# A change to a kernel

A Trainium2 kernel in raw Bass. Each change is traced through the code before it is run; then its result is given, and at the end why.

## The inputs

From the reference program:

~~~python
kernel_name = 'mk_adj_resnorm_d2_adj_r2_01cb90'
~~~

The reference program's inputs, by name, type and shape:

~~~text
x: float32 [128, 128, 128]
adj: float32 [128, 128]
L0_gnn_W1: float32 [256, 128]
L0_gnn_b1: float32 [256]
L0_gnn_g1: float32 [256]
L0_gnn_be1: float32 [256]
L0_gnn_W2: float32 [128, 256]
L0_gnn_b2: float32 [128]
L0_gnn_g2: float32 [128]
L0_gnn_be2: float32 [128]
L1_gnn_Wg0: float32 [128, 128]
L1_gnn_bg0: float32 [128]
L1_gnn_Wg1: float32 [128, 128]
L1_gnn_bg1: float32 [128]
L1_gnn_Wih: float32 [4, 512, 128]
L1_gnn_Whh: float32 [4, 512, 128]
L1_gnn_bih: float32 [4, 512]
L1_gnn_bhh: float32 [4, 512]
~~~

## The kernel

This version passes the check below. Parts that the changes do not touch are left out, as marked.

~~~python
from contextlib import ExitStack
from dataclasses import dataclass
import numpy as np
import concourse.bass as bass
from concourse import mybir
ALU = mybir.AluOpType
ACT = mybir.ActivationFunctionType
AX_X = mybir.AxisListType.X
F32 = mybir.dt.float32
F16 = mybir.dt.float16
P = 128
BANK = 512
CB = BANK // P
GB = 2 * CB
EPS = 1e-5
W_SCALE = 16.0
AGG_SCALE = 16.0
I, F, G, O = range(4)
T_TILE = 16
@dataclass(frozen=True)
class Unit:
    p: int
# ... lines 23 to 25 left out
    def first(self):
        return self.s == 0
    @property
    def last(self):
        return self.s == self.p - 1
    @property
    def kept(self):
        return self.p == 4 and self.last
    @property
    def windows(self):
        return min(CB, P // self.p - CB * self.tile)
    @property
    def cols(self):
        return BANK if self.p == 1 else self.windows * P
    @property
    def gates(self):
        return (G, I, O) if self.first else (G, I, F, O)
    @property
    def blocked(self):
        return self.p == 1 and self.tile >= N_GROUPED
    def times(self):
        t0 = self.p * CB * self.tile + self.s
        return slice(t0, t0 + self.p * (self.windows - 1) + 1, self.p)
def sources(u):
    if u.p == 2:
        return [Unit(1, N_GROUPED + (8 * u.tile + 7) // 32, 0)]
    if u.p == 3:
        return [Unit(2, k, 1) for k in range(12 * u.tile // 8, min(12 * u.tile + 11, 125) // 8 + 1)]
    if u.p == 4:
        return [Unit(2, k, 1) for k in (2 * u.tile, 2 * u.tile + 1)] + [
            Unit(3, k, 2) for k in range(16 * u.tile // 12, min((16 * u.tile + 15) // 12, 10) + 1)]
    return []
N_EARLY, N_GROUPED = 2 * 16, 28
LATE = """
# ... lines 60 to 70 left out
def late_units():
    order = [Unit(*(int(k) for k in word.split("."))) for word in LATE.split()]
    done = {Unit(1, n, 0) for n in range(N_EARLY)}
    for u in order:
        needs = sources(u) + ([Unit(u.p, u.tile, u.s - 1)] if not u.first else
                              [Unit(u.p, u.tile - CELLS[u.p], u.p - 1)] if u.tile >= CELLS[u.p] else [])
        assert all(v in done for v in needs)
        done.add(u)
    assert len(done) == N_EARLY + 16 * 2 + 11 * 3 + 8 * 4
    return order
CELLS = {2: 3, 3: 3, 4: 4}
FILLS = [()] + [(2 * g, 2 * g + 1) for g in range(13)] + [(26,), (27,)]
UNITS = [Unit(1, n, 0) for n in range(N_EARLY)] + late_units()
NUMBER = {u: n for n, u in enumerate(UNITS)}
GATE0 = [sum(len(u.gates) for u in UNITS[:n]) for n in range(len(UNITS) + 1)]
PART0 = [sum(not u.first for u in UNITS[:n]) for n in range(len(UNITS) + 1)]
HALVES0 = [sum(not u.kept for u in UNITS[:n]) for n in range(len(UNITS) + 1)]
EARLY_RING, LATE_RING = 3, 6
def needs_before(n):
    u = UNITS[n]
    return UNITS[n - 1] in sources(u) or (not u.first and UNITS[n - 1] == Unit(u.p, u.tile, u.s - 1))
def halves_through(n):
    return HALVES0[n + 1]
def gate_bank(q):
    return q % EARLY_RING if q < GATE0[N_GROUPED] else (q - GATE0[N_GROUPED]) % LATE_RING
def gate_before(q):
    first = GATE0[N_GROUPED]
    if q < first + EARLY_RING:
        return q - EARLY_RING
    return q - LATE_RING if q >= first + LATE_RING else -1
LN_PIECES = [(0, 0, 4), (0, 4, 8)] + [(g, 0, 8) for g in range(1, 16)]
N_SCALARE = 3
def pieces_through(g):
    return g + 2
def ln_slots():
    turns, adds, moments = {}, {}, {}
    end = len(UNITS) - 1
    def put(table, n, piece):
        table.setdefault(min(n, end), []).append(piece)
    fixed = {}
# ... lines 111 to 124 left out
    for at, piece in sorted(places):
        put(turns, at, piece)
        put(adds, at + 1, piece)
        if piece[1] >= 2:
            put(moments, at + 1, (piece[0], 0 if piece[1] == 2 else 3))
    return turns, adds, moments
TURNS, ADDS, MOMENTS = ln_slots()
def in_order(table):
    return [piece for n in sorted(table) for piece in table[n]]
TURN_ORDER, ADD_ORDER, MOMENT_ORDER = (in_order(t) for t in (TURNS, ADDS, MOMENTS))
TAIL = MOMENTS[len(UNITS) - 1]
N_TAIL = len(TAIL)
N_POOLED = len(MOMENT_ORDER) - N_TAIL
assert TURN_ORDER == ADD_ORDER
def moment_rows(piece):
    return range(0, 3) if piece[1] == 0 else range(3, 4)
def resnorm_gnn_kernel(nc, x, adj, W1, b1, g1, be1, W2, b2, g2, be2,
                       Wg0, bg0, Wg1, bg1, Wih, Whh, bih, bhh, out):
    B = x.shape[0]
    H1 = W1.shape[0] // P
    CHUNKS = B // CB
    GROUPS = B // GB
    GCOLS = GB * P
    PERIODS = Wih.shape[0]
    NG = 4 * PERIODS
    TILES = P // T_TILE
    assert x.shape[1:] == (P, P) and H1 == 2 and B == P and GROUPS == 16 and PERIODS == 4
    x_rows = x.rearrange("b n d -> n b d")
    x1_dram = nc.dram_tensor("x1_scratch", [B, P, P], F32, kind="Internal").ap()
    x1_rows = x1_dram.rearrange("b n d -> n b d")
    with ExitStack() as ctx:
        def sb(name, shape, dt=F32):
            return ctx.enter_context(nc.sbuf_tensor(name, shape, dt))
        def sem(name):
            return ctx.enter_context(nc.semaphore(name))
        ident = sb("ident", [P, P])
# ... lines 161 to 194 left out
        x1_tile = [half.rearrange("p k (t n) -> p (k t) n", n=P) for half in
                   [ring[:, 2 * k:2 * k + 2, :] for k in range(3)] + [slots[:, 10 + 2 * k:12 + 2 * k, :] for k in range(3)]]
        X1_RING = len(x1_tile)
        def z_slot(g):
            return slots[:, g, :].rearrange("p (b n) -> p b n", b=GB)
        def gnn16(g):
            return slots[:, g, :].bitcast(F16).rearrange("p (s h n) -> p s h n", s=2, h=2)
# ... lines 202 to 208 left out
        acts = work[:, 0:8, :].rearrange("p (k g) n -> p k g n", k=2)
        relu1 = [ring[:, k, :].rearrange("p (h n) -> p h n", h=H1) for k in (4, 5)] + \
            [work[:, k:k + H1, :] for k in (0, H1)]
        RELUS = 4
        LEAD = 3
        RELU_ORDER = [(c, 0) for c in range(LEAD)] + [(c, 1) for c in range(LEAD)] + \
# ... lines 215 to 223 left out
        N_CONSTS = 8
        W_JOBS = (2 * NG - 4) // 4
        U1_BIAS_AT = 8
        W_BANK = (6, 7, 0, 1, 0, 1, 2)
        W_FIRST = 4
        W_LO_AT = [2 + 2 * job for job in range(W_FIRST)]
        W_LOAD_AT = [6 + 2 * job for job in range(W_JOBS)]
# ... lines 231 to 233 left out
        end_stats = sb("end_stats", [P, 2, 4, CB, 6])
        end_mv = sb("end_mv", [P, TILES, 5, 4 * CB])
        ps = ctx.enter_context(nc.psum_tensor("ps", [P, 8, BANK], F32))
        OUT = (2, 3, 4, 5)
        U0, Z, H0, U1, GNN = (3, 4), (5, 6), (7, 3), (4, 5), (6, 7)
        TURN = 6
        N_BLOCKED_GROUP = GROUPS - 2
# ... lines 241 to 258 left out
                             "ln_offset", "x1_ready"))
        u0_summed, u0_copied = sem("u0_summed"), sem("u0_copied")
        h0_summed, h0_copied = sem("h0_summed"), sem("h0_copied")
        u1_summed, u1_copied = sem("u1_summed"), sem("u1_copied")
        gnn_summed, gnn_hi_done, gnn_lo_done = sem("gnn_summed"), sem("gnn_hi_done"), sem("gnn_lo_done")
        gate_summed, gate_done, cell_part, cell_done, tanh_done, hid_done, hi_done, lo_done = (
            sem(n) for n in ("gate_summed", "gate_done", "cell_part", "cell_done", "tanh_done", "hid_done",
                             "hi_done", "lo_done"))
        x1_loaded = [sem(f"x1_loaded{k}") for k in range(X1_RING)]
        h_turned, end_added, end_stats_done, end_step, end_var, end_rstd, end_scaled, tail_scaled = (
            sem(n) for n in ("h_turned", "end_added", "end_stats_done", "end_step", "end_var", "end_rstd",
                             "end_scaled", "tail_scaled"))
        out_written = [sem(f"out_written{k}") for k in range(X1_RING)]
        def split_weights(job):
            if job < PERIODS:
                return wih[:, :, job * BANK:(job + 1) * BANK]
            return whh[:, :, (job - PERIODS) * BANK:(job - PERIODS + 1) * BANK]
        def wait(eng, semaphore, count):
            if not isinstance(count, int) or count > 0:
                eng.wait_ge(semaphore, count)
        def columns(buffer, u):
            if u.blocked:
                return buffer[:, 0:BANK].rearrange("k (q t b) -> k t q b", q=4, b=CB)
            if u.p == 1:
                return buffer[:, 0:BANK].rearrange("k (t b) -> k t b", b=CB)
            return buffer[:, 0:u.cols].rearrange("k (w b) -> k w b", b=B)
        def gate_columns(buffer, u):
            if u.blocked:
                return buffer[:, 0:BANK].rearrange("k (g h n) -> k g h n", g=2, h=2)
            return columns(buffer, u)
        def unit_input(u, part):
            if u.blocked:
                n0 = (u.tile - N_GROUPED) * P
                return last_gnn16[:, :, part, :, n0:n0 + P]
            if u.p == 1:
                return gnn16(u.tile // 2)[:, part, u.tile % 2, :].rearrange("k (t b) -> k t b", b=CB)
            return hist[:, part, u.times(), :]
        def unit_output(u, part):
            if u.blocked:
                t0 = 32 * (u.tile - N_GROUPED)
                return hist[:, part, t0:t0 + 32, B - 4 * CB:B].rearrange("k t (q b) -> k t q b", b=CB)
            if u.p == 1:
                return hist[:, part, :, u.tile * CB:(u.tile + 1) * CB]
            if u.last:
                return hist[:, part, u.times(), :]
            return columns(hid_bufs[u.p, u.tile % CELLS[u.p]][:, part, :], u)
        def unit_cell(n):
            u = UNITS[n]
            if u.p == 1:
                return acts[:, n % 2, G, :]
            return cell_bufs[u.p, u.tile % CELLS[u.p]][:, 0:u.cols]
        block = ctx.enter_context(nc.Block())
        @block.sync
        def _(sp):
            sp.dma_start(adj_n[:], adj).then_inc(ld_adj, 16)
            def load_x(c, slot):
                wait(sp, agg_summed, c - 3)
                sp.dma_start(x_in[:, slot, :].rearrange("p (b d) -> p b d", b=CB),
                             x_rows[:, c * CB:(c + 1) * CB, :]).then_inc(x_loaded[slot], 16)
            sp.dma_start(w12_rows[:, 0:2, :], W1.rearrange("(j p) d -> p j d", p=P)).then_inc(ld_w12, 16)
            sp.dma_start(w12_rows[:, 2:4, :].rearrange("p j d -> p (j d)"), W2).then_inc(ld_w12, 16)
            for c in range(4):
                load_x(c, c)
            sp.wait_ge(consts_done, 1)
            for row, v in ((VB1, b1), (VG1, g1), (VBE1, be1), (VB2, b2), (VG2, g2), (VBE2, be2), (VBG0, bg0)):
                sp.dma_start(vec_rows[row:row + v.shape[0] // P, :],
                             v.rearrange("(r p) -> r p", p=P)).then_inc(ld_vec, 16)
            for row, v in ((VIH, bih), (VHH, bhh)):
                sp.dma_start(vec_rows[row:row + NG, :],
                             v.rearrange("a (r p) -> (a r) p", p=P)).then_inc(ld_vec, 16)
            sp.dma_start(bg1_rows, bg1.rearrange("(a n) -> a n", a=1).broadcast_to([P, P])).then_inc(ld_bg, 16)
            sp.dma_start(wg0_sb[:], Wg0).then_inc(ld_wg, 16)
            sp.dma_start(wg1_sb[:], Wg1).then_inc(ld_wg, 16)
            def load_weights(job):
                rows = Wih[job] if job < PERIODS else Whh[job - PERIODS + 1]
                sp.dma_start(lstm_rows[:, 4 * job:4 * job + 4, :], rows.rearrange("(g p) d -> p g d", p=P))\
                    .then_inc(ld_lstm[job], 16)
# ... lines 336 to 339 left out
            def load_residual(g):
                sp.dma_start(res[g % 4], x_rows[:, g * GB:(g + 1) * GB, :]).then_inc(res_loaded[g % 4], 16)
            def spill(g):
                sp.wait_ge(x1_ready, pieces_through(g))
                sp.dma_start(x1_rows[:, g * GB:(g + 1) * GB, :], res[g % 4]).then_inc(x1_spilled[g % 4], 16)
            sp.wait_ge(chan_summed, H1 * CHUNKS)
            for g in range(4):
                load_residual(g)
            for g in range(GROUPS):
                spill(g)
                if 2 <= g < GROUPS - 2:
                    sp.wait_ge(x1_spilled[(g - 2) % 4], 16 * ((g - 2) // 4 + 1))
                    sp.wait_ge(u0_summed, 2 * (g - 1))
                    load_residual(g + 2)
            def load_x1(tile):
                sp.dma_start(x1_tile[tile % X1_RING], x1_dram[:, tile * T_TILE:(tile + 1) * T_TILE, :])\
                    .then_inc(x1_loaded[tile % X1_RING], 16)
            for k in range(4):
                sp.wait_ge(x1_spilled[k], 16 * (GROUPS // 4))
            sp.wait_ge(gnn_summed, 2 * GROUPS)
            sp.wait_ge(gate_done, GATE0[N_EARLY])
            for tile in range(X1_RING):
                load_x1(tile)
            for n, piece in enumerate(MOMENT_ORDER):
                if n < N_POOLED:
                    sp.wait_ge(end_scaled, n + 1)
                else:
                    sp.wait_ge(tail_scaled, n - N_POOLED + 1)
                tile, rows = piece[0], slice(moment_rows(piece).start, moment_rows(piece).stop)
                sp.dma_start(
                    out[:, tile * T_TILE:(tile + 1) * T_TILE, :].rearrange(
                        "b (m r) d -> b m r d", r=4)[:, :, rows, :],
                    x1_tile[tile % X1_RING].rearrange("p (m r) d -> p m r d", r=4)[:, :, rows, :])\
                    .then_inc(out_written[tile % X1_RING], 16)
                if piece[1] == 3 and tile + X1_RING < TILES:
                    sp.wait_ge(out_written[tile % X1_RING], 32 * (tile // X1_RING + 1))
                    load_x1(tile + X1_RING)
            for k in range(X1_RING):
                sp.wait_ge(out_written[k], 32 * len(range(k, TILES, X1_RING)))
        @block.gpsimd
        def _(pool):
            nc.gpsimd.memset(vec_rows, 0.0).then_inc(consts_done, 1)
            nc.gpsimd.memset(ident[:], 0.0).then_inc(consts_done, 1)
            nc.gpsimd.memset(ident16[:], 0.0).then_inc(consts_done, 1)
            nc.gpsimd.memset(ones[:], 1.0).then_inc(consts_done, 1)
            nc.gpsimd.memset(minus_half[:], -0.5).then_inc(consts_done, 1)
            nc.gpsimd.memset(small[:], 0.0).then_inc(consts_done, 1)
            pool.wait_ge(consts_done, 6)
            for m in (ident, ident16):
                nc.gpsimd.affine_select(out=m[:], in_=m[:], compare_op=ALU.not_equal, fill=1.0, base=0,
                                        pattern=[[-1, P]], channel_multiplier=1).then_inc(consts_done, 1)
            pool.wait_ge(prep_dve, DEG_STEP)
            nc.gpsimd.tensor_tensor(small[:, 4:5], small[:, 3:4], minus_half[:, 0:1], ALU.pow)\
                .then_inc(dinv_done, 1)
            for k in range(H1 + 1):
                rstd = bn_rstd[:, k:k + 1]
                pool.wait_ge(bn_moments, k + 1)
                nc.gpsimd.tensor_tensor(rstd, mean_var[:, k, 1:2], minus_half[:, 0:1], ALU.pow).then_inc(bn_rstd_done, 1)
            for n, (g, b0, b1) in enumerate(LN_PIECES):
                mv = ln_mv[:, g % 2, :, :]
                pool.wait_ge(ln_var, n + 1)
                nc.gpsimd.tensor_tensor(mv[:, 4, b0:b1], mv[:, 3, b0:b1], minus_half[:, 0:b1 - b0], ALU.pow)\
                    .then_inc(ln_rstd, 1)
                pool.wait_ge(ln_step, 4 * (n + 1))
                pool.wait_ge(ln_rstd, n + 1)
                if n < N_SCALARE:
                    nc.gpsimd.tensor_tensor(mv[:, 2, b0:b1], mv[:, 1, b0:b1], mv[:, 4, b0:b1], ALU.mult)\
                        .then_inc(ln_offset, 1)
                    continue
                if n == N_SCALARE:
                    pool.wait_ge(x1_ready, n)
                for b in range(GB):
                    row = res[g % 4][:, b, :]
                    last = nc.gpsimd.tensor_scalar(row, row, mv[:, 1, b:b + 1], mv[:, 4, b:b + 1],
                                                   ALU.subtract, ALU.mult)
                last.then_inc(x1_ready, 1)
            for n, piece in enumerate(MOMENT_ORDER):
                tile, rows = piece[0], moment_rows(piece)
                cols = slice(rows.start * CB, rows.stop * CB)
                mv = end_mv[:, tile, :, :]
                pool.wait_ge(end_var, n + 1)
                nc.gpsimd.tensor_tensor(mv[:, 4, cols], mv[:, 3, cols], minus_half[:, 0:CB * len(rows)], ALU.pow)\
                    .then_inc(end_rstd, 1)
                if n >= N_POOLED:
                    continue
                pool.wait_ge(end_step, 4 * (n + 1))
                pool.wait_ge(end_rstd, n + 1)
                for r in rows:
                    for m in range(CB):
                        row = x1_tile[tile % X1_RING][:, 4 * m + r, :]
                        k = r * CB + m
                        last = nc.gpsimd.tensor_scalar(row, row, mv[:, 1, k:k + 1], mv[:, 4, k:k + 1],
                                                       ALU.subtract, ALU.mult)
                last.then_inc(end_scaled, 1)
        @block.tensor
        def _(pe):
            def keep_busy(bank, times):
                for _ in range(times):
                    nc.tensor.matmul(ps[:, bank, 0:P], ones[:], ones[:], start=True, stop=True)
# ... lines 439 to 441 left out
            pe.wait_ge(ld_adj, 16)
            nc.tensor.transpose(ps[:, 0, 0:P], adj_n[:], ident[:]).then_inc(prep_pe, 1)
            keep_busy(3, 2)
            pe.wait_ge(ld_w12, 32)
# ... lines 446 to 449 left out
            pe.wait_ge(prep_dve, SCALED_STEP)
            nc.tensor.transpose(ps[:, 4, 0:P], tmp_pp[:], ident[:]).then_inc(prep_pe, 1)
            def aggregate(c):
                pe.wait_ge(x_loaded[c % 4], 16 * (c // 4 + 1))
                wait(pe, agg_lo_done, c - 1)
                for b in range(CB):
                    last = nc.tensor.matmul(ps[:, c % 2, b * P:(b + 1) * P], x_in[:, c % 4, b * P:(b + 1) * P],
                                            ahatT[:], start=True, stop=True)
                last.then_inc(agg_summed, 1)
            def low(c, h):
                pe.wait_ge(agg_lo_done, c + 1)
                nc.tensor.matmul(ps[:, 2 + 2 * (c % 2) + h, :], w1T[:, 0, h * P:(h + 1) * P], aggT[:, c % 2, 1, :],
                                 start=False, stop=True).then_inc(chan_summed, 1)
            def channels(c):
                pe.wait_ge(agg_hi_done, c + 1)
# ... lines 465 to 476 left out
            def turn_weights(job):
                pe.wait_ge(ld_lstm[job], 16)
                for j in range(4):
                    last = nc.tensor.transpose(ps[:, W_BANK[job], j * P:(j + 1) * P],
                                               lstm_rows[:, job * 4 + j, :], ident[:])
                last.then_inc(w_turned, 1)
# ... lines 483 to 506 left out
            def second_layer(c, h):
                if h == 0:
                    wait(pe, out_stored, c + 1 - len(OUT))
                pe.wait_ge(relu_done, RELU_ORDER.index((c, h)) + 1)
                last = nc.tensor.matmul(ps[:, OUT[c % 4], :], w2T[:, h, :], relu1[c % RELUS][:, h, :],
                                        start=(h == 0), stop=(h == H1 - 1))
                if h == H1 - 1:
                    last.then_inc(out_summed, 1)
# ... lines 515 to 521 left out
            def lstm_unit(n):
                u = UNITS[n]
                before = None if u.first else Unit(u.p, u.tile, u.s - 1)
                x_hi, x_lo = unit_input(u, 0), unit_input(u, 1)
                if before:
                    h_hi, h_lo = unit_output(before, 0), unit_output(before, 1)
                def weights(table, j, shift=0):
                    col = (4 * (u.p - 1 - shift) + u.gates[j]) * P
                    return table[:, 0, col:col + P], table[:, 1, col:col + P]
                def acc(j):
                    return gate_columns(ps[:, gate_bank(GATE0[n] + j), :], u)
                def high_inputs(j):
                    wait(pe, gate_done, gate_before(GATE0[n] + j) + 1)
                    w_hi, w_lo = weights(wih, j)
                    nc.tensor.matmul(acc(j), w_hi, x_hi, start=True, stop=False)
                    nc.tensor.matmul(acc(j), w_lo, x_hi, start=False, stop=False)
                def high_state(j):
                    w_hi, w_lo = weights(whh, j, 1)
                    nc.tensor.matmul(acc(j), w_hi, h_hi, start=False, stop=False)
                    nc.tensor.matmul(acc(j), w_lo, h_hi, start=False, stop=False)
                def low_inputs(j):
                    last = nc.tensor.matmul(acc(j), weights(wih, j)[0], x_lo, start=False, stop=u.first)
                    if u.first:
                        last.then_inc(gate_summed, 1)
                def low_state(j):
                    nc.tensor.matmul(acc(j), weights(whh, j, 1)[0], h_lo, start=False, stop=True)\
                        .then_inc(gate_summed, 1)
                if u.p == 1:
                    pe.wait_ge(gnn_lo_done, 2 * GROUPS if u.blocked else u.tile + 1)
                else:
                    pe.wait_ge(hi_done, halves_through(max(NUMBER[v] for v in sources(u))))
                high_inputs(0)
                if before:
                    pe.wait_ge(hi_done, halves_through(NUMBER[before]))
                    high_state(0)
                high_inputs(1)
                if before:
                    high_state(1)
                if u.p > 1:
                    pe.wait_ge(lo_done, halves_through(max(NUMBER[v] for v in sources(u))))
                low_inputs(0)
                if before:
                    pe.wait_ge(lo_done, halves_through(NUMBER[before]))
                    low_state(0)
                low_inputs(1)
                if before:
                    low_state(1)
                for j in range(2, len(u.gates)):
                    high_inputs(j)
                    if before:
                        high_state(j)
                    low_inputs(j)
                    if before:
                        low_state(j)
            def blocked_group(n, g):
                u = UNITS[n]
                def gate(j):
                    return gate_columns(ps[:, gate_bank(GATE0[n] + j), :], u)[:, g, :, :]
                def weights(j, part):
                    return wih[:, part, u.gates[j] * P:(u.gates[j] + 1) * P]
# ... lines 582 to 592 left out
            def turn_z(g, busy=(0, 0)):
                for h in range(2):
                    pe.wait_ge(z_ready, 1 + h if g == 0 else g + 2)
                    wait(pe, y_ready, 2 * (g - 1) + h + 1)
                    if h == 0:
# ... lines 598 to 605 left out
            def mix_u0(g):
                for h in range(2):
                    pe.wait_ge(x1_ready, 1 + h if g == 0 else pieces_through(g))
                    wait(pe, h0_copied if h == 0 else u1_copied, 2 * g if h == 0 else 2 * g - 1)
                    for b in range(CB):
                        last = nc.tensor.matmul(ps[:, U0[h], b * P:(b + 1) * P], res[g % 4][:, h * CB + b, :],
                                                adjT[:], start=True, stop=True)
                    last.then_inc(u0_summed, 1)
                    if g == 0 and h == 0:
                        keep_busy(H0[0], 4)
            def layer_h0(g):
                for h in range(2):
                    pe.wait_ge(u0_copied, 2 * g + h + 1)
                    if h == 0:
                        wait(pe, gnn_lo_done, 2 * g)
                    nc.tensor.matmul(ps[:, H0[h], :], wg0_sb[:], z_slot(g)[:, h * CB:(h + 1) * CB, :].rearrange(
                        "p b n -> p (b n)"), start=True, stop=True).then_inc(h0_summed, 1)
            def layer_u1(g):
                for h in range(2):
                    pe.wait_ge(h0_copied, 2 * g + h + 1)
                    if h == 1:
                        wait(pe, y_ready, 2 * min(g + 2, GROUPS - 1) + 1)
                    for b in range(CB):
                        last = nc.tensor.matmul(ps[:, U1[h], b * P:(b + 1) * P], h0T[:, h * CB + b, :],
                                                wg1_sb[:], start=True, stop=True)
                    last.then_inc(u1_summed, 1)
            def mix_gnn(g):
                for h in range(2):
                    pe.wait_ge(u1_copied, 2 * g + h + 1)
                    if h == 0:
                        wait(pe, y_ready, 2 * min(g + 2, GROUPS - 1) + 2)
                    by_time = ps[:, GNN[h], :].rearrange("p (n b) -> p n b", b=CB)
                    for b in range(CB):
                        last = nc.tensor.matmul(by_time[:, :, b], u1[:, h * CB + b, :], adjT[:],
                                                start=True, stop=True)
                    last.then_inc(gnn_summed, 1)
            def turn_h(tile, r):
                n = TURN_ORDER.index((tile, r))
                last = NUMBER[Unit(4, tile, 3)]
                if r == 3:
                    pe.wait_ge(hid_done, last + 1)
                else:
                    pe.wait_ge(lo_done, halves_through(max(NUMBER[v] for v in sources(Unit(4, tile, 0)))))
                wait(pe, end_added, n - 1)
                for m in range(CB):
                    t = tile * T_TILE + 4 * m + r
                    acc = ps[:, TURN + n % 2, m * P:(m + 1) * P]
                    if r == 3:
                        done = nc.tensor.transpose(acc, acts[:, last % 2, O, m * P:(m + 1) * P], ident[:])
                        continue
                    nc.tensor.matmul(acc, hist[:, 0, t, :], ident16[:], start=True, stop=False)
                    done = nc.tensor.matmul(acc, hist[:, 1, t, :], ident16[:], start=False, stop=True)
                done.then_inc(h_turned, 1)
            pe.wait_ge(out_stored, CHUNKS)
            turn_z(0, busy=(0, 2))
# ... lines 661 to 675 left out
            for n in (N_GROUPED, N_GROUPED + 1):
                blocked_group(n, 0)
            for n in (N_GROUPED, N_GROUPED + 1):
                blocked_group(n, 1)
            for n in range(N_GROUPED + 2, N_EARLY):
                lstm_unit(n)
            for n in range(N_EARLY, len(UNITS)):
                lstm_unit(n)
                for tile, r in TURNS.get(n, ()):
                    turn_h(tile, r)
        @block.scalar
        def _(act):
            act.wait_ge(consts_done, 6)
            nc.scalar.activation(act_warm[:], ones[:, 0:1], ACT.Sigmoid)
            def agg_hi(c):
                act.wait_ge(agg_summed, c + 1)
                wait(act, chan_summed, H1 * (c - 1))
                nc.scalar.activation(aggT[:, c % 2, 0, :], ps[:, c % 2, :], ACT.Copy).then_inc(agg_hi_done, 1)
            def store_channels(c):
                for h in range(H1):
                    act.wait_ge(chan_summed, H1 * c + h + 1)
                    nc.scalar.activation(store[:, h, c * BANK:(c + 1) * BANK], ps[:, 2 + 2 * (c % 2) + h, :],
                                         ACT.Identity, bias=vec[:, VB1 + h:VB1 + h + 1],
                                         scale=1.0 / (AGG_SCALE * W_SCALE))\
                        .then_inc(chan_stored, 1)
            def weights_hi(job):
                act.wait_ge(w_turned, job + 1)
                nc.scalar.activation(split_weights(job)[:, 0, :], ps[:, W_BANK[job], :], ACT.Copy,
                                     scale=W_SCALE).then_inc(w_hi_done, 1)
            agg_hi(0)
            act.wait_ge(prep_dve, VEC_STEP)
            for c in range(CHUNKS):
                if c + 1 < CHUNKS:
# ... lines 709 to 712 left out
            def relu_half(c, h):
                if h == 0:
                    wait(act, out_summed, c + 1 - RELUS)
                if c == 0:
                    act.wait_ge(bn_ready, h + 1)
                nc.scalar.activation(relu1[c % RELUS][:, h, :], store[:, h, c * BANK:(c + 1) * BANK], ACT.Relu,
                                     bias=bn_shift[:, h:h + 1], scale=bn_scale[:, h:h + 1])\
                    .then_inc(relu_done, 1)
            for c, h in RELU_ORDER:
                relu_half(c, h)
            for job in range(W_FIRST, W_JOBS):
                weights_hi(job)
            act.wait_ge(bn_ready, H1 + 1)
            def gates(n, js=range(4)):
                u = UNITS[n]
                for j, gate in enumerate(u.gates):
                    if j not in js:
                        continue
                    q = GATE0[n] + j
                    act.wait_ge(gate_summed, q + 1)
                    if j == 0 and n >= 2:
                        before = UNITS[n - 2]
                        if before.kept:
                            act.wait_ge(h_turned, TURN_ORDER.index((before.tile, 3)) + 1)
                        else:
                            act.wait_ge(lo_done, halves_through(n - 2))
                    row = 4 * (u.p - 1) + gate
                    nc.scalar.activation(acts[:, n % 2, gate, 0:u.cols], ps[:, gate_bank(q), 0:u.cols],
                                         ACT.Tanh if gate == G else ACT.Sigmoid,
                                         bias=gate_bias[:, row:row + 1], scale=1.0 / W_SCALE)\
                        .then_inc(gate_done, 1)
            def tanh_cell(n):
                act.wait_ge(cell_done, n + 1)
                nc.scalar.activation(tanh_c[:, n % 2, 0:UNITS[n].cols], unit_cell(n), ACT.Tanh)\
                    .then_inc(tanh_done, 1)
            def affine_z(g, cols=slice(0, GCOLS)):
                z = slots[:, g, cols]
                nc.scalar.activation(z, z, ACT.Identity, bias=bn_shift[:, H1:H1 + 1],
                                     scale=bn_scale[:, H1:H1 + 1]).then_inc(z_ready, 1)
            def x1_scale(n):
                g, b0, b1 = LN_PIECES[n]
                act.wait_ge(ln_offset, n + 1)
                for b in range(b0, b1):
                    row = res[g % 4][:, b, :]
                    last = nc.scalar.activation(row, row, ACT.Identity, bias=ln_mv[:, g % 2, 2, b:b + 1],
                                                scale=ln_mv[:, g % 2, 4, b:b + 1])
                last.then_inc(x1_ready, 1)
            def copy_u0(g, h):
                act.wait_ge(u0_summed, 2 * g + h + 1)
                nc.scalar.activation(slots[:, g, h * BANK:(h + 1) * BANK], ps[:, U0[h], :], ACT.Copy)\
                    .then_inc(u0_copied, 1)
            def hidden_hi(n):
                u = UNITS[n]
                act.wait_ge(hid_done, n + 1)
                nc.scalar.activation(unit_output(u, 0), columns(acts[:, n % 2, O, :], u), ACT.Copy).then_inc(hi_done, 1)
            def gnn_hi(g, h):
                act.wait_ge(gnn_summed, 2 * g + h + 1)
                nc.scalar.activation(gnn16(g)[:, 0, h, :], ps[:, GNN[h], :], ACT.Relu).then_inc(gnn_hi_done, 1)
            affine_z(0, slice(0, BANK))
# ... lines 772 to 791 left out
                    gates(n, (2,))
                    tanh_cell(n)
                gnn_hi(g, 0)
                gnn_hi(g, 1)
                for n in FILLS[g][1:]:
                    hidden_hi(n)
            for n in range(N_GROUPED, len(UNITS)):
                gates(n)
                tanh_cell(n)
        @block.vector
        def _(dve):
            steps = [0]
            def step(instruction):
                instruction.then_inc(prep_dve, 1)
                steps[0] += 1
            def link(instruction):
                step(instruction)
                dve.wait_ge(prep_dve, steps[0])
            rsum, csum, diag, deg, dinv = (small[:, k:k + 1] for k in range(5))
# ... lines 811 to 833 left out
            def agg_lo(c):
                dve.wait_ge(agg_hi_done, c + 1)
                nc.vector.tensor_tensor(aggT[:, c % 2, 1, :], ps[:, c % 2, :], aggT[:, c % 2, 0, :], ALU.subtract)\
                    .then_inc(agg_lo_done, 1)
# ... lines 838 to 851 left out
            def u1_biases():
                dve.wait_ge(ld_bg, 16)
                dve.wait_ge(prep_pe, 6)
                for b in range(CB):
                    step(nc.vector.tensor_tensor(u1_bias[:, b, :], bg1_rows, ps[:, 6, 0:P], ALU.subtract))
                assert steps[0] == PREP_STEPS
            def channel_stats(c, h):
                dve.wait_ge(chan_stored, H1 * c + h + 1)
                nc.vector.bn_stats(st1[:, h, c, :], store[:, h, c * BANK:(c + 1) * BANK]).then_inc(chan_stats, 1)
            def add_eps(m2):
                nc.vector.tensor_scalar(m2, m2, EPS * B * P, None, ALU.add).then_inc(eps_added, 1)
            def weights_lo(job):
                dve.wait_ge(w_hi_done, job + 1)
                parts = split_weights(job)
                nc.vector.scalar_tensor_tensor(parts[:, 1, :], ps[:, W_BANK[job], :], W_SCALE, parts[:, 0, :],
                                               ALU.mult, ALU.subtract).then_inc(w_lo_done, 1)
# ... lines 868 to 878 left out
            def batch_norm(k, gamma, beta):
                cols = slice(k, k + 1)
                dve.wait_ge(bn_rstd_done, k + 1)
                dve.wait_ge(bn_moments, k + 1)
                nc.vector.tensor_tensor(bn_scale[:, cols], vec[:, gamma:gamma + 1], bn_rstd[:, cols], ALU.mult)\
                    .then_inc(bn_step, 1)
                dve.wait_ge(bn_step, 2 * k + 1)
                nc.vector.tensor_tensor(bn_shift[:, cols], mean_var[:, k, 0:1], bn_scale[:, cols], ALU.mult)\
                    .then_inc(bn_step, 1)
                dve.wait_ge(bn_step, 2 * k + 2)
                nc.vector.tensor_tensor(bn_shift[:, cols], vec[:, beta:beta + 1], bn_shift[:, cols],
                                        ALU.subtract).then_inc(bn_ready, 1)
            dve.wait_ge(eps_added, 1)
            def channel_moments(h):
                dve.wait_ge(chan_stats, H1 * CHUNKS - 1 + h)
                nc.vector.bn_aggr(mean_var[:, h, :], st1[:, h, :, :].rearrange("p c s -> p (c s)"))\
                    .then_inc(bn_moments, 1)
# ... lines 896 to 900 left out
            def out_statistics(c):
                dve.wait_ge(out_summed, c + 1)
                nc.vector.bn_stats(st2[:, c, :], ps[:, OUT[c % 4], :]).then_inc(out_stats, 1)
            def store_out(c):
                nc.vector.tensor_scalar(store[:, 0, c * BANK:(c + 1) * BANK], ps[:, OUT[c % 4], :],
                                        vec[:, VB2:VB2 + 1], None, ALU.add).then_inc(out_stored, 1)
# ... lines 907 to 938 left out
            def hidden(n):
                u = UNITS[n]
                hid = acts[:, n % 2, O, 0:u.cols]
                dve.wait_ge(gate_done, GATE0[n + 1])
                dve.wait_ge(tanh_done, n + 1)
                nc.vector.tensor_tensor(hid, hid, tanh_c[:, n % 2, 0:u.cols], ALU.mult).then_inc(hid_done, 1)
            def hidden_hi(n):
                u = UNITS[n]
                dve.wait_ge(hid_done, n + 1)
                nc.vector.tensor_copy(unit_output(u, 0), columns(acts[:, n % 2, O, :], u)).then_inc(hi_done, 1)
            def hidden_lo(n):
                u = UNITS[n]
                dve.wait_ge(hi_done, halves_through(n))
                nc.vector.tensor_tensor(unit_output(u, 1), columns(acts[:, n % 2, O, :], u), unit_output(u, 0),
                                        ALU.subtract).then_inc(lo_done, 1)
            def residual(g, h):
                dve.wait_ge(res_loaded[g % 4], 16 * (g // 4 + 1))
                dve.wait_ge(z_turned, 2 * g + h + 1)
                y = res[g % 4][:, h * CB:(h + 1) * CB, :].rearrange("p b n -> p (b n)")
                nc.vector.tensor_tensor(y, ps[:, Z[h], :], y, ALU.add).then_inc(y_ready, 1)
            def moments(stats, mv, steps, steps_before, var_done, sign=1.0):
                (even, even_m2), (odd, odd_m2) = ((stats[:, :, k], stats[:, :, k + 1]) for k in (1, 4))
                diff, mean, m2, var = (mv[:, k, :] for k in range(4))
                nc.vector.tensor_tensor(diff, even, odd, ALU.subtract).then_inc(steps, 1)
                nc.vector.scalar_tensor_tensor(m2, even_m2, P * EPS, odd_m2, ALU.add, ALU.add).then_inc(steps, 1)
                dve.wait_ge(steps, steps_before + 1)
                nc.vector.scalar_tensor_tensor(mean, diff, -0.5 * sign, even, ALU.mult,
                                               ALU.add if sign > 0 else ALU.subtract).then_inc(steps, 1)
                nc.vector.scalar_tensor_tensor(var, diff, 0.25, diff, ALU.mult, ALU.mult).then_inc(steps, 1)
                dve.wait_ge(steps, steps_before + 4)
                nc.vector.scalar_tensor_tensor(var, m2, 1.0 / P, var, ALU.mult, ALU.add).then_inc(var_done, 1)
            def x1_moments(n):
                g, b0, b1 = LN_PIECES[n]
                dve.wait_ge(y_ready, 2 * g + b1 // CB)
                for b in range(b0, b1):
                    nc.vector.bn_stats(ln_stats[:, b, :], res[g % 4][:, b, :]).then_inc(y_stats, 1)
                if g >= 2:
                    dve.wait_ge(x1_ready, pieces_through(g - 2))
                dve.wait_ge(y_stats, GB * g + b1)
                moments(ln_stats[:, b0:b1, :], ln_mv[:, g % 2, :, b0:b1], ln_step, 4 * n, ln_var,
                        sign=-1.0 if n < N_SCALARE else 1.0)
            def relu_h0(g, h):
                dve.wait_ge(h0_summed, 2 * g + h + 1)
                nc.vector.tensor_tensor(h0T[:, h * CB:(h + 1) * CB, :].rearrange("p b n -> p (b n)"), ps[:, H0[h], :],
                                        minus_c[:].rearrange("p b n -> p (b n)"), ALU.max).then_inc(h0_copied, 1)
            def bias_u1(g, h):
                dve.wait_ge(u1_summed, 2 * g + h + 1)
                nc.vector.tensor_tensor(u1[:, h * CB:(h + 1) * CB, :].rearrange("p b n -> p (b n)"), ps[:, U1[h], :],
                                        u1_bias[:].rearrange("p b n -> p (b n)"), ALU.add).then_inc(u1_copied, 1)
            def gnn_lo(g):
                for h in range(2):
                    dve.wait_ge(gnn_hi_done, 2 * g + h + 1)
                    nc.vector.scalar_tensor_tensor(gnn16(g)[:, 1, h, :], ps[:, GNN[h], :], 0.0,
                                                   gnn16(g)[:, 0, h, :], ALU.max, ALU.subtract)\
                        .then_inc(gnn_lo_done, 1)
            def end_add(tile, r):
                n = ADD_ORDER.index((tile, r))
                rows = x1_tile[tile % X1_RING].rearrange("p (m r) d -> p r m d", r=4)[:, r, :, :]
                dve.wait_ge(h_turned, n + 1)
                dve.wait_ge(x1_loaded[tile % X1_RING], 16 * (tile // X1_RING + 1))
                nc.vector.tensor_tensor(rows, ps[:, TURN + n % 2, :].rearrange("p (m d) -> p m d", m=CB), rows,
                                        ALU.add).then_inc(end_added, 1)
            def end_row_stats(tile, r):
                rows = x1_tile[tile % X1_RING].rearrange("p (m r) d -> p r m d", r=4)[:, r, :, :]
                dve.wait_ge(end_added, ADD_ORDER.index((tile, r)) + 1)
                for m in range(CB):
                    nc.vector.bn_stats(end_stats[:, tile % 2, r, m, :], rows[:, m, :]).then_inc(end_stats_done, 1)
            def end_moments(piece):
                n = MOMENT_ORDER.index(piece)
                tile, rows = piece[0], moment_rows(piece)
                dve.wait_ge(end_stats_done, CB * (ADD_ORDER.index((tile, rows.stop - 1)) + 1))
                cols = slice(rows.start * CB, rows.stop * CB)
                moments(end_stats[:, tile % 2, :, :, :].rearrange("p r m s -> p (r m) s")[:, cols, :],
                        end_mv[:, tile, :, cols], end_step, 4 * n, end_var)
            def end_scale(piece):
                n = MOMENT_ORDER.index(piece)
                tile = piece[0]
                dve.wait_ge(end_step, 4 * (n + 1))
                dve.wait_ge(end_rstd, n + 1)
                for r in moment_rows(piece):
                    for m in range(CB):
                        row = x1_tile[tile % X1_RING][:, 4 * m + r, :]
                        k = r * CB + m
                        last = nc.vector.tensor_scalar(row, row, end_mv[:, tile, 1, k:k + 1],
                                                       end_mv[:, tile, 4, k:k + 1], ALU.subtract, ALU.mult)
                last.then_inc(tail_scaled, 1)
            residual(0, 0)
            x1_moments(0)
            residual(0, 1)
            x1_moments(1)
            residual(1, 0)
            residual(1, 1)
            x1_moments(2)
            weights_lo(W_JOBS - 1)
# ... lines 1033 to 1058 left out
            for n in range(N_GROUPED, len(UNITS)):
# ... lines 1060 to 1062 left out
                cell(n)
                if delayed and not UNITS[n - 1].kept:
                    hidden_lo(n - 1)
                if n < end:
                    for tile, r in ADDS.get(n, ()):
                        end_add(tile, r)
                        end_row_stats(tile, r)
                    for piece in MOMENTS.get(n, ()):
                        end_moments(piece)
                else:
                    for tile, r in ADDS[end][:-1]:
                        end_add(tile, r)
                hidden(n)
                if not UNITS[n].kept:
                    hidden_hi(n)
            for tile, r in ADDS[end]:
                if (tile, r) == ADDS[end][-1]:
                    end_add(tile, r)
                end_row_stats(tile, r)
                for piece in MOMENTS[end]:
                    if (tile, r) == (piece[0], moment_rows(piece).stop - 1):
                        end_moments(piece)
            for piece in TAIL:
                end_scale(piece)
DEG_STEP = 9
SCALED_STEP = 10
AHAT_STEP = 11
W1T_STEP = 13
VEC_STEP = 14
RS_STEP = 17
MINUS_C_STEP = 21
PREP_STEPS = 26
_INS = ['x', 'adj', 'L0_gnn_W1', 'L0_gnn_b1', 'L0_gnn_g1', 'L0_gnn_be1', 'L0_gnn_W2', 'L0_gnn_b2',
        'L0_gnn_g2', 'L0_gnn_be2', 'L1_gnn_Wg0', 'L1_gnn_bg0', 'L1_gnn_Wg1', 'L1_gnn_bg1',
        'L1_gnn_Wih', 'L1_gnn_Whh', 'L1_gnn_bih', 'L1_gnn_bhh']
_OUTS = [((128, 128, 128), 'float32')]
def kernel(**inputs):
# ... lines 1100 to 1105 left out
    for name in _INS:
        a = _np.ascontiguousarray(inputs[name])
        arrays[f"in_{name}_dram"] = a
        args.append(nc.dram_tensor(f"in_{name}_dram", a.shape, _mybir.dt.from_np(a.dtype), kind="ExternalInput").ap())
    for i, (shape, dtype) in enumerate(_OUTS):
        dt = _mybir.dt.from_np(_np.dtype(dtype))
        args.append(nc.dram_tensor(f"out_{i}_dram", shape, dt, kind="ExternalOutput").ap())
# ... lines 1113 to 1117 left out
~~~

## The check

Each version is built for the chip and then run in the instruction-level simulator with its race detector on. The run must end, and the outputs must be finite and agree with the reference within bounds. A version can fail by a data race, a semaphore race, a deadlock, NaN or inf, wrong values, a read of memory that it has not written, or a refusal by the build. The simulator fills memory that was never written with NaN and refuses most reads of bytes that still belong to an earlier tile.

## Change 1, to the kernel above

~~~diff
--- before.py
+++ after.py
@@ -133,8 +133,9 @@
     return [piece for n in sorted(table) for piece in table[n]]
 TURN_ORDER, ADD_ORDER, MOMENT_ORDER = (in_order(t) for t in (TURNS, ADDS, MOMENTS))
 TAIL = MOMENTS[len(UNITS) - 1]
-N_TAIL = len(TAIL)
-N_POOLED = len(MOMENT_ORDER) - N_TAIL
+BY_SCALARE = [(5, 3), (6, 3)]
+POOLED = [piece for piece in MOMENT_ORDER if piece not in TAIL and piece not in BY_SCALARE]
+assert TAIL == [(6, 3), (7, 3)] and MOMENT_ORDER[-3:] == [(5, 3)] + TAIL
 assert TURN_ORDER == ADD_ORDER
 def moment_rows(piece):
     return range(0, 3) if piece[1] == 0 else range(3, 4)
@@ -265,6 +266,7 @@
             sem(n) for n in ("gate_summed", "gate_done", "cell_part", "cell_done", "tanh_done", "hid_done",
                              "hi_done", "lo_done"))
         x1_loaded = [sem(f"x1_loaded{k}") for k in range(X1_RING)]
+        end_offset, end_scaled_act, tail_summed = sem("end_offset"), sem("end_scaled_act"), sem("tail_summed")
         h_turned, end_added, end_stats_done, end_step, end_var, end_rstd, end_scaled, tail_scaled = (
             sem(n) for n in ("h_turned", "end_added", "end_stats_done", "end_step", "end_var", "end_rstd",
                              "end_scaled", "tail_scaled"))
@@ -307,6 +309,11 @@
             if u.p == 1:
                 return acts[:, n % 2, G, :]
             return cell_bufs[u.p, u.tile % CELLS[u.p]][:, 0:u.cols]
+        def tail_acc(piece, m, count=1):
+            bank = TURN + TURN_ORDER.index(piece) % 2
+            if piece == TAIL[-1] and m >= 2:
+                bank = gate_bank(GATE0[len(UNITS) - 1] - 1)
+            return ps[:, bank, m * P:(m + count) * P]
         block = ctx.enter_context(nc.Block())
         @block.sync
         def _(sp):
@@ -361,10 +368,12 @@
             for tile in range(X1_RING):
                 load_x1(tile)
             for n, piece in enumerate(MOMENT_ORDER):
-                if n < N_POOLED:
-                    sp.wait_ge(end_scaled, n + 1)
+                if piece in POOLED:
+                    sp.wait_ge(end_scaled, POOLED.index(piece) + 1)
+                elif piece in BY_SCALARE:
+                    sp.wait_ge(end_scaled_act, BY_SCALARE.index(piece) + 1)
                 else:
-                    sp.wait_ge(tail_scaled, n - N_POOLED + 1)
+                    sp.wait_ge(tail_scaled, 1)
                 tile, rows = piece[0], slice(moment_rows(piece).start, moment_rows(piece).stop)
                 sp.dma_start(
                     out[:, tile * T_TILE:(tile + 1) * T_TILE, :].rearrange(
@@ -420,10 +429,14 @@
                 pool.wait_ge(end_var, n + 1)
                 nc.gpsimd.tensor_tensor(mv[:, 4, cols], mv[:, 3, cols], minus_half[:, 0:CB * len(rows)], ALU.pow)\
                     .then_inc(end_rstd, 1)
-                if n >= N_POOLED:
+                if piece == TAIL[-1]:
                     continue
                 pool.wait_ge(end_step, 4 * (n + 1))
                 pool.wait_ge(end_rstd, n + 1)
+                if piece in BY_SCALARE:
+                    nc.gpsimd.tensor_tensor(mv[:, 2, cols], mv[:, 1, cols], mv[:, 4, cols], ALU.mult)\
+                        .then_inc(end_offset, 1)
+                    continue
                 for r in rows:
                     for m in range(CB):
                         row = x1_tile[tile % X1_RING][:, 4 * m + r, :]
@@ -639,6 +652,24 @@
                         last = nc.tensor.matmul(by_time[:, :, b], u1[:, h * CB + b, :], adjT[:],
                                                 start=True, stop=True)
                     last.then_inc(gnn_summed, 1)
+            def sum_residual(tile, r):
+                pe.wait_ge(x1_loaded[tile % X1_RING], 16 * (tile // X1_RING + 1))
+                pe.wait_ge(end_added, TURN_ORDER.index((tile, r)) - 1 if (tile, r) == TAIL[0] else len(TURN_ORDER) - 2)
+                rows = x1_tile[tile % X1_RING].rearrange("p (m r) d -> p r m d", r=4)[:, r, :, :]
+                for m, count in ((0, 4),) if (tile, r) == TAIL[0] else ((0, 2), (2, 2)):
+                    acc = tail_acc((tile, r), m, count).rearrange("p (m d) -> p m d", d=P)
+                    if m == 2:
+                        pe.wait_ge(gate_done, GATE0[len(UNITS) - 1])
+                    nc.tensor.matmul(acc, ident[:], rows[:, m:m + count, :], start=True, stop=False)
+            def sum_hidden(tile, r):
+                last = NUMBER[Unit(4, tile, 3)]
+                pe.wait_ge(hid_done, last + 1)
+                for m in range(CB):
+                    ends = m == 3 or (m == 1 and (tile, r) == TAIL[-1])
+                    done = nc.tensor.matmul(tail_acc((tile, r), m), acts[:, last % 2, O, m * P:(m + 1) * P], ident[:],
+                                            start=False, stop=ends)
+                    if ends:
+                        done.then_inc(tail_summed, 1)
             def turn_h(tile, r):
                 n = TURN_ORDER.index((tile, r))
                 last = NUMBER[Unit(4, tile, 3)]
@@ -682,7 +713,12 @@
             for n in range(N_EARLY, len(UNITS)):
                 lstm_unit(n)
                 for tile, r in TURNS.get(n, ()):
-                    turn_h(tile, r)
+                    if (tile, r) not in TAIL:
+                        turn_h(tile, r)
+            for tile, r in TAIL:
+                sum_residual(tile, r)
+            for tile, r in TAIL:
+                sum_hidden(tile, r)
         @block.scalar
         def _(act):
             act.wait_ge(consts_done, 6)
@@ -798,6 +834,17 @@
             for n in range(N_GROUPED, len(UNITS)):
                 gates(n)
                 tanh_cell(n)
+            def end_scale(piece):
+                tile, r = piece
+                act.wait_ge(end_offset, BY_SCALARE.index(piece) + 1)
+                for m in range(CB):
+                    row = x1_tile[tile % X1_RING][:, 4 * m + r, :]
+                    k = r * CB + m
+                    last = nc.scalar.activation(row, tail_acc(piece, m) if piece in TAIL else row, ACT.Identity,
+                                                bias=end_mv[:, tile, 2, k:k + 1], scale=end_mv[:, tile, 4, k:k + 1])
+                last.then_inc(end_scaled_act, 1)
+            for piece in BY_SCALARE:
+                end_scale(piece)
         @block.vector
         def _(dve):
             steps = [0]
@@ -1000,27 +1047,32 @@
                                         ALU.add).then_inc(end_added, 1)
             def end_row_stats(tile, r):
                 rows = x1_tile[tile % X1_RING].rearrange("p (m r) d -> p r m d", r=4)[:, r, :, :]
-                dve.wait_ge(end_added, ADD_ORDER.index((tile, r)) + 1)
+                if (tile, r) not in TAIL:
+                    dve.wait_ge(end_added, ADD_ORDER.index((tile, r)) + 1)
                 for m in range(CB):
-                    nc.vector.bn_stats(end_stats[:, tile % 2, r, m, :], rows[:, m, :]).then_inc(end_stats_done, 1)
+                    row = rows[:, m, :]
+                    if (tile, r) in TAIL:
+                        dve.wait_ge(tail_summed, 1 if (tile, r) == TAIL[0] else 2 + m // 2)
+                        row = tail_acc((tile, r), m)
+                    nc.vector.bn_stats(end_stats[:, tile % 2, r, m, :], row).then_inc(end_stats_done, 1)
             def end_moments(piece):
                 n = MOMENT_ORDER.index(piece)
                 tile, rows = piece[0], moment_rows(piece)
                 dve.wait_ge(end_stats_done, CB * (ADD_ORDER.index((tile, rows.stop - 1)) + 1))
                 cols = slice(rows.start * CB, rows.stop * CB)
                 moments(end_stats[:, tile % 2, :, :, :].rearrange("p r m s -> p (r m) s")[:, cols, :],
-                        end_mv[:, tile, :, cols], end_step, 4 * n, end_var)
+                        end_mv[:, tile, :, cols], end_step, 4 * n, end_var,
+                        sign=-1.0 if piece in BY_SCALARE else 1.0)
             def end_scale(piece):
                 n = MOMENT_ORDER.index(piece)
-                tile = piece[0]
+                tile, r = piece
                 dve.wait_ge(end_step, 4 * (n + 1))
                 dve.wait_ge(end_rstd, n + 1)
-                for r in moment_rows(piece):
-                    for m in range(CB):
-                        row = x1_tile[tile % X1_RING][:, 4 * m + r, :]
-                        k = r * CB + m
-                        last = nc.vector.tensor_scalar(row, row, end_mv[:, tile, 1, k:k + 1],
-                                                       end_mv[:, tile, 4, k:k + 1], ALU.subtract, ALU.mult)
+                for m in range(CB):
+                    k = r * CB + m
+                    last = nc.vector.tensor_scalar(x1_tile[tile % X1_RING][:, 4 * m + r, :], tail_acc(piece, m),
+                                                   end_mv[:, tile, 1, k:k + 1], end_mv[:, tile, 4, k:k + 1],
+                                                   ALU.subtract, ALU.mult)
                 last.then_inc(tail_scaled, 1)
             residual(0, 0)
             x1_moments(0)
@@ -1069,21 +1121,13 @@
                         end_row_stats(tile, r)
                     for piece in MOMENTS.get(n, ()):
                         end_moments(piece)
-                else:
-                    for tile, r in ADDS[end][:-1]:
-                        end_add(tile, r)
                 hidden(n)
                 if not UNITS[n].kept:
                     hidden_hi(n)
-            for tile, r in ADDS[end]:
-                if (tile, r) == ADDS[end][-1]:
-                    end_add(tile, r)
-                end_row_stats(tile, r)
-                for piece in MOMENTS[end]:
-                    if (tile, r) == (piece[0], moment_rows(piece).stop - 1):
-                        end_moments(piece)
             for piece in TAIL:
-                end_scale(piece)
+                end_row_stats(*piece)
+                end_moments(piece)
+            end_scale(TAIL[-1])
 DEG_STEP = 9
 SCALED_STEP = 10
 AHAT_STEP = 11
~~~

### Trace

1. Hunks in the diff's order.
 - `BY_SCALARE`, `POOLED` and an assert on `TAIL` replace `N_TAIL` and `N_POOLED`.
 - Semaphores `end_offset`, `end_scaled_act` and `tail_summed` are new.
 - `tail_acc` picks a PSUM bank for a tail piece.
 - SP waits are re-sorted among `end_scaled`, `end_scaled_act` and `tail_scaled`.
 - GpSimd writes `mv[:, 2, cols]` for two pieces.
 - TensorE gets `sum_residual` and `sum_hidden`, and skips `turn_h` for `TAIL`.
 - ScalarE gets `end_scale` for (5,3) and (6,3).
 - VectorE stats and scaling read `tail_acc`; the `end_add` calls for the tail go.

2. Piece numbers. There are 32 turns (8 tiles, r 0..3) and 16 moment pieces. Adds and moments of a piece go to the same slot `at + 1`, clamped to `end`. An r of 0 or 1 added at `end` would drag its r=2 piece, and so moment (tile,0), into `TAIL`; the assert excludes that. So `ADDS[end]` is exactly (6,3),(7,3), with indices 30 and 31, moment indices 14 and 15, and (5,3) at 13. The removed `else` and final loop dropped adds for those two pieces only.

3. Banks. `TURN + index % 2`: (6,3) gets bank 6, and (7,3) gets bank 7 for m 0,1. For m 2,3 the bank is `gate_bank(GATE0[end] - 1)`, call it b, within 0..5. The last unit has four gates (p=4, not first), which take b+1..b+4 mod 6. Does the last unit touch b? No. `pe.wait_ge(gate_done, GATE0[len(UNITS) - 1])` means ScalarE has finished its read of b by unit end-1.

4. Are banks 6 and 7 free for `sum_residual`? (6,3) waits for `end_added` 30-1 = 29, so index 28, the last user of bank 6, is added. (7,3) waits for 32-2 = 30, so index 29 in bank 7 is added. `end_added` now peaks at 30 because the tail adds are gone; both counts are reachable, since VectorE does those adds at slots before `end`.

5. Accumulation. (6,3): one matmul with `start=True` over 512 columns of bank 6, then four 128-column matmuls with `start=False`. The Trainium skill's PSUM page says `first_mm` clears the bank's bits and that a later matmul without it adds where bits are set; all 512 columns were set, so each adds. (7,3): one start in bank 7 over columns 0:256 and one in b over 256:512; no second start follows in either bank. `stop` is set once per bank, on the last matmul; the same page says `last_mm` has no effect. Values: `ident.T @ rows` gives rows [b, d], and `acts.T @ ident` gives the hidden state with b on partitions, the old transpose. The column m*P matches t = 16*tile + 4m + 3.

6. Operands: fp32 `ident` with fp32 rows of shape [128, count, 128], at most 512 columns, out shape the same. Legal for TensorE. The rows come from `load_x1`; `x1_loaded[tile % 6]` at 32 for tiles 6 and 7 is the second load into slots 0 and 1. GpSimd touches only rows r 0..2 of these tiles, which are other bytes.

7. Is the hidden state of (4,6,3) still in `acts` when `sum_hidden` runs, after the whole last unit? And `gates(n)` waits, for `before.kept` at n-2, for `h_turned` at index+1, which is 31 for tile 6; `h_turned` now stops at 30. If NUMBER of (4,6,3) were end-2, ScalarE at unit end would wait for ever. If it is end-1, no unit end+1 exists and the buffer stays whole. The `LATE` text is left out. All of 4.5.3 precedes in moment order, so end-2 would need 4.7.2 directly before 4.7.3, a back-to-back dependency that the schedule appears built to avoid; the interleaving 4.7.2, 4.6.3, 4.7.3 puts it at end-1. Not proven by printed lines, but they show no failure.

8. `tail_summed`: increments come from TensorE only, in the order (6,3) m=3, (7,3) m=1, (7,3) m=3, giving 1, 2, 3. VectorE waits for 1, then 2 for m 0,1 and 3 for m 2,3. The TensorE page says matmuls complete in program order, so each value has one meaning. VectorE reads bank 6 while TensorE writes 7 and b, and bank 7 while TensorE writes b: no shared bank.

9. ScalarE on bank 6 for (6,3): it waits for `end_offset` 2, which follows `end_var` 15, which follows VectorE's stats of bank 6 by `end_stats_done` 4*31 = 124; 30*4 + 4 = 124 is met. VectorE then works on banks 7 and b. ScalarE writes x1 rows that TensorE read before `tail_summed` 1. Ordered.

10. Could ScalarE's own order block? Its `end_scale` calls stand after the last `tanh_cell`, so `hid_done` of the last unit, which `sum_hidden` needs for (7,3), does not depend on them. GpSimd handles moments 13, 14, 15 in order; of the other engines, each waits only on VectorE. SP waits in the same order. No cycle.

11. Signs. With `sign=-1.0`, mean = 0.5*diff - even = -mean; `mv[2]` = -mean*rstd; ScalarE gives scale*x + bias = (x - mean)*rstd. For the others sign 1 and subtract, mult. `mv[2]` held m2, last read by the var instruction that increments `end_var`, on which GpSimd waits before overwriting. Columns 12..15 equal `k = r*CB + m`. All three rows of `end_mv` are written before use.

12. (5,3) on ScalarE: the row sits in SBUF x1 slot 5, added at a slot before `end`, its stats completed before `end_var` 14. Output DMA waits for `end_scaled_act` 1. `POOLED` holds 13 pieces, so `POOLED.index + 1` runs 1..13 with GpSimd's increments. `tail_scaled` 1 is the single last piece.

13. VectorE's `end_scale(TAIL[-1])` waits for `end_step` 64 and `end_rstd` 16; both reach these, since GpSimd does its pow before `continue`. It reads banks 7 and b, one PSUM tensor input each, and writes SBUF. Legal.

14. Weighing: counts, banks and signs close. The riskiest new access is `sum_hidden` reading `acts` after the last unit, with the stale `h_turned` wait beside it; it rests on (4,6,3) being unit end-1, as a left-out line would show. The new bank b is closed by the `gate_done` wait. The forecast is a pass, with deadlock as the remaining risk.

Verdict before the run: it passes the check (chance of passing: 79 in 100).

### Result

The version passed the check.

## Why change 1 passed

A near version failed with a data race:

~~~text
PsumBankConflict: PSUM bank conflict (core 0): DVE READ(ps) and the earlier PE WRITE(ps) both use PSUM bank 6, partitions 0-31, and nothing orders them: the earlier instruction is PE instruction #3346 and engine DVE is only synchronized with PE instructions through #3343.
Prior Instruction I-5460 :  PE Matmult out=[dt.float32@ps_set+3456:[[4096, 128], [1, 128]]] in=[dt.float32@ident_set:[[128, 128], [1, 128]], dt.float32@work_set+3968:[[5120, 128], [1, 128]]] start_tensor_calc=False stop_tensor_calc=True tile_size=(128, 128) tile_position=(0, 0)  update:S[tail_summed]++1
[cut]
~~~

From that version to this one:

~~~diff
--- before.py
+++ after.py
@@ -310,6 +310,9 @@
                 return acts[:, n % 2, G, :]
             return cell_bufs[u.p, u.tile % CELLS[u.p]][:, 0:u.cols]
-        def tail_acc(piece, m):
-            return ps[:, TURN + TURN_ORDER.index(piece) % 2, m * P:(m + 1) * P]
+        def tail_acc(piece, m, count=1):
+            bank = TURN + TURN_ORDER.index(piece) % 2
+            if piece == TAIL[-1] and m >= 2:
+                bank = gate_bank(GATE0[len(UNITS) - 1] - 1)
+            return ps[:, bank, m * P:(m + count) * P]
         block = ctx.enter_context(nc.Block())
         @block.sync
@@ -654,12 +657,18 @@
                 pe.wait_ge(end_added, TURN_ORDER.index((tile, r)) - 1 if (tile, r) == TAIL[0] else len(TURN_ORDER) - 2)
                 rows = x1_tile[tile % X1_RING].rearrange("p (m r) d -> p r m d", r=4)[:, r, :, :]
-                acc = ps[:, TURN + TURN_ORDER.index((tile, r)) % 2, :].rearrange("p (m d) -> p m d", m=CB)
-                nc.tensor.matmul(acc, ident[:], rows, start=True, stop=False)
+                for m, count in ((0, 4),) if (tile, r) == TAIL[0] else ((0, 2), (2, 2)):
+                    acc = tail_acc((tile, r), m, count).rearrange("p (m d) -> p m d", d=P)
+                    if m == 2:
+                        pe.wait_ge(gate_done, GATE0[len(UNITS) - 1])
+                    nc.tensor.matmul(acc, ident[:], rows[:, m:m + count, :], start=True, stop=False)
             def sum_hidden(tile, r):
                 last = NUMBER[Unit(4, tile, 3)]
                 pe.wait_ge(hid_done, last + 1)
                 for m in range(CB):
-                    nc.tensor.matmul(tail_acc((tile, r), m), acts[:, last % 2, O, m * P:(m + 1) * P], ident[:],
-                                     start=False, stop=(m == CB - 1)).then_inc(tail_summed, 1)
+                    ends = m == 3 or (m == 1 and (tile, r) == TAIL[-1])
+                    done = nc.tensor.matmul(tail_acc((tile, r), m), acts[:, last % 2, O, m * P:(m + 1) * P], ident[:],
+                                            start=False, stop=ends)
+                    if ends:
+                        done.then_inc(tail_summed, 1)
             def turn_h(tile, r):
                 n = TURN_ORDER.index((tile, r))
@@ -1044,5 +1053,5 @@
                     row = rows[:, m, :]
                     if (tile, r) in TAIL:
-                        dve.wait_ge(tail_summed, CB * TAIL.index((tile, r)) + m + 1)
+                        dve.wait_ge(tail_summed, 1 if (tile, r) == TAIL[0] else 2 + m // 2)
                         row = tail_acc((tile, r), m)
                     nc.vector.bn_stats(end_stats[:, tile % 2, r, m, :], row).then_inc(end_stats_done, 1)
~~~

The easiest place to break was VectorE reading tail sums while TensorE still wrote the same PSUM bank. In the near version, each of the four `sum_hidden` matmuls incremented `tail_summed`, and `bn_stats` waited for `CB * TAIL.index((tile, r)) + m + 1`. The first row's read thus began while later matmuls could still write other columns of that bank.

The message names this: offset 3456 is 6*512 + 384, so the write is the m = 3 matmul of (6,3) in bank 6. VectorE is synchronized only through #3343, three instructions before #3346, so the read is likely the m = 0 `bn_stats`. Disjoint columns do not help. The message and the Trainium skill's PSUM page both judge by bank and quadrant.

The passing version increments only under `if ends:`, and VectorE waits for `1 if (tile, r) == TAIL[0] else 2 + m // 2`. All of bank 6 is written before its first read. For (7,3), `tail_acc` puts m = 2, 3 in another bank, so reading bank 7 after count 2 meets no write there; bank b is read after count 3. That bank is free because of `pe.wait_ge(gate_done, GATE0[len(UNITS) - 1])`, and the last unit's four gates use the next four banks of six.

On a chip. No chip run of this version is shown, and a pass in the simulator leaves that open.

The trace in hindsight. The forecast was right. Step 8 decided it, with the bank map of step 3: counts 1, 2, 3 and no bank shared between a read and a pending write. 

Step 7 rested on the left-out `LATE` text and a guess about the schedule. The result settles it for the simulator: a wait for `h_turned` 31, with only 30 turns, would have hung. The near version's message agrees: `work_set+3968` is 7*512 + 384, buffer 1 of `acts`, so (4,6,3) has an odd number. With 129 units, end - 1 is 127, odd; end - 2 is 126, even.

To carry over. When a consumer is let in after part of a group of matmuls, check by PSUM bank, not by column, whether later matmuls of the group still write the bank being read. If a half is moved to another bank, find the wait that frees that bank.
